# A change to a kernel

A Trainium2 kernel in Tile for eight cores. Each change is traced through the code before it is run; then its result is given, and at the end why.

## The inputs

From the reference program:

~~~python
kernel_name = 'mk_seq_postln_d1_jaxref_r8_2f11e6'
_drawn_inputs = setup_float32
def setup_float32(seed: int=0):
    np.random.seed(seed)
    _w = jnp.asarray
    def _L0_attn_setup():
        import jax, jax.numpy as jnp
        import numpy as np
        EMBED = 128
        WIN = 128
        NUM_HEADS = 16
        HQ = 16
        HKV = 4
        HEAD_DIM = EMBED // NUM_HEADS
        G = HQ // HKV
        key = jax.random.key(0)
        k = jax.random.split(key, 5)
        B, S = (1, 256)
        x = jax.random.normal(k[0], (B, S, EMBED), dtype=jnp.float32)
        Wq = jax.random.normal(k[1], (HQ * HEAD_DIM, EMBED), dtype=jnp.float32) * 0.02
        Wk = jax.random.normal(k[2], (HKV * HEAD_DIM, EMBED), dtype=jnp.float32) * 0.02
        Wv = jax.random.normal(k[3], (HKV * HEAD_DIM, EMBED), dtype=jnp.float32) * 0.02
        Wo = jax.random.normal(k[4], (EMBED, HQ * HEAD_DIM), dtype=jnp.float32) * 0.02
        return {'x': x, 'Wq': Wq, 'Wk': Wk, 'Wv': Wv, 'Wo': Wo}
    _L0_attn_in = _L0_attn_setup()
    def _L0_ffn_setup():
        import jax, jax.numpy as jnp
        import numpy as np
        TOP_K = 2
        key = jax.random.key(0)
        ks = jax.random.split(key, 5)
        B, T, D, E, F = (2, 256, 128, 8, 256)
        scale_d = 1.0 / np.sqrt(D)
        scale_f = 1.0 / np.sqrt(F)
        return {'x': jax.random.normal(ks[0], (B, T, D), jnp.float32), 'kernel_router_DE': jax.random.normal(ks[1], (D, E), jnp.float32) * scale_d, 'kernel_gating_EDF': jax.random.normal(ks[2], (E, D, F), jnp.float32) * scale_d, 'kernel_up_EDF': jax.random.normal(ks[3], (E, D, F), jnp.float32) * scale_d, 'kernel_down_EFD': jax.random.normal(ks[4], (E, F, D), jnp.float32) * scale_f}
    _L0_ffn_in = _L0_ffn_setup()
    _d = {'L0_attn_x': _L0_attn_in['x'], 'L0_attn_Wq': _L0_attn_in['Wq'], 'L0_attn_Wk': _L0_attn_in['Wk'], 'L0_attn_Wv': _L0_attn_in['Wv'], 'L0_attn_Wo': _L0_attn_in['Wo'], 'L0_ffn_kernel_router_DE': _L0_ffn_in['kernel_router_DE'], 'L0_ffn_kernel_gating_EDF': _L0_ffn_in['kernel_gating_EDF'], 'L0_ffn_kernel_up_EDF': _L0_ffn_in['kernel_up_EDF'], 'L0_ffn_kernel_down_EFD': _L0_ffn_in['kernel_down_EFD']}
    _x0 = _d['L0_attn_x']
    _d['L0_attn_x'] = jax.random.normal(jax.random.fold_in(jax.random.key(0), 1), (2, 2048, 128), dtype=_x0.dtype)
    del _x0
    return _d
def setup_float32(seed=0):
    import zlib
    import numpy as np
    out = dict(_drawn_inputs(seed))
    spreads = {}
    factors = {'L0_attn_Wq': 8.0, 'L0_attn_Wk': 8.0, 'L0_attn_Wv': 2.886}
    for name, (base, spread) in spreads.items():
        noise = np.random.default_rng([zlib.crc32(name.encode()), seed]).standard_normal(out[name].shape)
        drawn = base * np.exp(spread * noise) if base else spread * noise
        out[name] = jnp.asarray(drawn.astype(out[name].dtype))
    for name, factor in factors.items():
        out[name] = (out[name] * factor).astype(out[name].dtype)
    return out
def setup_inputs():
    return {k: jnp.asarray(v).astype(jnp.bfloat16) for k, v in setup_float32(0).items()}
~~~

## The kernel

This version passes the check below.

~~~python
import contextlib
import numpy as np
import ml_dtypes
import concourse.bass as bass
import concourse.tile as tile
from concourse import mybir
BF = mybir.dt.bfloat16
F32 = mybir.dt.float32
U32 = mybir.dt.uint32
ACT = mybir.ActivationFunctionType
ALU = mybir.AluOpType
ET = mybir.EngineType
T = 512
SCALE = float(1.0 / np.sqrt(8.0).astype(np.float32))
EPS = 1e-5
BIG = 3.0e38
NEG = -1.0e30
TINY, HUGE = 1.0e-30, 1.0e30
ORDER = """
    ME0:DV AL0 AF0 SC00 XC00:AC SC01 XC01:AC SC10 XC10:AC SC11 ME1:DV AE0 M00:DV SC20 M01:DV AC0 M10:DV
    XC11:AC SC21 XC20:AC SC30 EV0:DV AL1 AE1 M11:DV M20:DV AF1 AC1 SC31 XC21:AC EV1:AC M21:DV TN0 TN1
    NR0:DV AT0:DV AL2 AE2 AF2 SF30 XC30:AC M30:DV TA0 AC2 XC31:AC M31:DV EA0:AC PO0 BN0:DV XF30:AC SF31
    XF31:AC AG0:DV RS0:GP EV2:DV AL3 AE3 AC3 TBL:AC XN0:DV AF3 EV3:DV TN2 TX0 EX0:AC EXF0:DV TN3 G02
    SG02:AC G00 NR1:DV AT1:DV RL0 RM0:DV U02 TA1 XL0:GP SG00:AC OK:DV G04 RH0:DV RT0:AC RI0:DV UE02:AC
    EA1:DV RD0:DV G03 SG04:AC SG03:AC RX0:DV RR0:DV PO1 RO0:DV RU0:GP RE0:DV RES0 U03 OL:DV TOT G01
    RC0:DV BN1:DV RP0:DV U00 RQ0:AC AG1:DV SG01:AC FL:DV UE00:AC RW0:DV G06 RS1:GP SG06:AC WB02 H02:GP
    G07 H03:DV SG07:AC XM02:DV U01 WB03 H00:GP G05 XN1:DV TX1 WS03:AC EX1:AC XL1:GP U05 UE05:AC H01:DV
    U04 SG05:AC XM03:DV WB00 G13 EXF1:DV RL1 H04:DV SG13:AC RM1:DV H05:GP RH1:DV RT1:AC U07 H07:DV
    RD1:DV RI1:DV RR1:DV WS00:AC HW01:GP G10 SG10:AC U10 UE10:AC RX1:DV D04 RE1:DV RC1:DV RO1:DV G11 U06
    RP1:DV WB01 D05 RQ1:AC RU1:DV WS01:AC D07 G12 D01 SG11:AC RW1:DV WB13 WS13:AC U13 H06:DV HW02:DV U11
    D06 WB12 UE11:AC D02 H10:DV HW03:DV H13:DV D03 HW00:GP D00 G14 H11:DV XM13:GP WS12:AC XM12:DV WB10
    B20:DV A20:DV SG12:AC SG14:AC WS10:AC U12 H12:DV G16 SG16:AC R20:GP U14 H14:DV G17 HW11:GP WB11
    Y0:DV WS11:AC HW10:DV U17 HW13:DV UE17:AC RES1 SG17:AC U16 H16:DV D14 SEND0:GP G15 U15 D11 D13 D10
    H17:DV D16 D17 SG15:AC H15:DV HW12:GP D12 D15 B21:DV A21:DV R21:GP Y1:DV
"""
def input_shard_spec() -> dict[str, tuple]:
    return {}
def kernel(tc: tile.TileContext, ins: dict, outs: list) -> None:
    nc = tc.nc
    x = ins["L0_attn_x"][:, :, :].rearrange("b s d -> (b s) d")
    out = outs[0][:, :, :].rearrange("b s d -> (b s) d")
    PE, AC, DV, GP, SP = nc.tensor, nc.scalar, nc.vector, nc.gpsimd, nc.sync
    p = np.arange(128)[:, None]
    q = np.arange(128)[None, :]
    ident = (p == q).astype(np.float32)
    mcomb = np.where((p // 32 == q // 32) & (p < q), 0.0, BIG)
    mext = np.where(p % 32 <= np.arange(32)[None, :], BIG, 0.0)
    sel = (p % 32 == np.repeat(np.arange(2), 128)[None, :]).astype(np.float32)
    cbf = nc.inline_tensor(
        np.concatenate([ident, mcomb, mext], axis=1).astype(ml_dtypes.bfloat16), name="cbf"
    )
    kq = np.concatenate([(p % 32 == 9), (p % 32 == 8) | (p % 32 == 10)], axis=1).astype(np.float32)
    dist = np.arange(384)[None, :] - 128 - p
    wmask = nc.inline_tensor(np.where(np.abs(dist) <= 128, 0.0, NEG).astype(ml_dtypes.bfloat16), name="wmask")
    c32 = nc.inline_tensor(
        np.concatenate([kq, np.tile(np.arange(8, dtype=np.float32)[None], (128, 1)), ident, np.full((128, 1), -0.5), np.ones((128, 1))], axis=1).astype(np.float32),
        name="c32",
    )
    fl = np.zeros((8, 128, 2), np.float32)
    fl[:, :, :] = ((p % 32 == 8) | (p % 32 == 10))[None]
    for r in range(8):
        if r % 4 == 0:
            fl[r, 9::32, 0] = NEG
        if r % 4 == 3:
            fl[r, 9::32, 1] = NEG
    flt = nc.inline_tensor(fl, name="flt")
    pid = SP.partition_id()
    es = contextlib.ExitStack()
    with es:
        cpool = es.enter_context(tc.sbuf_pool(name="const", bufs=1))
        wpool = es.enter_context(tc.sbuf_pool(name="work", bufs=2))
        xs = cpool.tile([128, 2, 2, 128], BF, name="xs")
        xh = cpool.tile([128, 2, 128], BF, name="xh")
        cb = cpool.tile([128, 288], BF, name="cb")
        cf = cpool.tile([128, 140], F32, name="cf")
        flg = cpool.tile([128, 2], F32, name="flg")
        wq = cpool.tile([128, 128], BF, name="wq")
        wkv = cpool.tile([32, 2, 128], BF, name="wkv")
        wo = cpool.tile([128, 128], BF, name="wo")
        rt = cpool.tile([128, 8], BF, name="rt")
        wg = cpool.tile([128, 8, 256], BF, name="wg")
        wu = cpool.tile([128, 8, 256], BF, name="wu")
        wd = cpool.tile([128, 8, 2, 128], BF, name="wd")
        idb = cb[:, 0:128]
        mc = cb[:, 128:256]
        me = cb[:, 256:288]
        qbias = cf[:, 0:1]
        kbias = cf[:, 1:2]
        mhalf = cf[:, 138:139]
        ones = cf[:, 139:140]
        iota8 = cf[:, 2:10]
        idf = cf[:, 10:138]
        xT = cpool.tile([128, 6, 128], BF, name="xT")
        wqT = cpool.tile([128, 4, 4, 32], BF, name="wqT")
        wkT = cpool.tile([128, 4, 32], BF, name="wkT")
        wvT = cpool.tile([128, 32], BF, name="wvT")
        wm = cpool.tile([128, 384], BF, name="wm")
        junk = cpool.tile([128, 512], BF, name="junk")
        cnt = cpool.tile([128, 1], F32, name="cnt")
        idh = cpool.tile([128, 128], BF, name="idh")
        bad = cpool.tile([1, 1], mybir.dt.int32, name="bad")
        sgs = {(h, e): cpool.tile([128, 2, 256], BF, name=f"sg{h}{e}") for h in range(2) for e in range(8)}
        hhs = {(h, e): cpool.tile([128, 2, 256], BF, name=f"hh{h}{e}") for h in range(2) for e in range(8)}
        nd = [cpool.tile([128, 4, 128], BF, name=f"nd{i}") for i in range(4)]
        QT = [cpool.tile([128, 4, 128], BF, name=f"QT{i}") for i in range(4)]
        KT = cpool.tile([128, 6, 128], BF, name="KT")
        KTm = cpool.tile([128, 3, 4, 128], BF, name="KTm")
        V = cpool.tile([128, 6, 4, 32], BF, name="V")
        Vm = cpool.tile([128, 3, 4, 128], BF, name="Vm")
        Ve = cpool.tile([128, 4, 4, 128], BF, name="Ve")
        woT = cpool.tile([128, 128], BF, name="woT")
        attnT = [cpool.tile([128, 256], BF, name=f"attnT{h}") for h in range(2)]
        PE_ = cpool.tile([128, 4, 4, 4, 32], BF, name="PE_")
        x1 = [cpool.tile([128, 2, 128], F32, name=f"x1_{h}") for h in range(2)]
        xhi = [cpool.tile([128, 2, 128], BF, name=f"xhi{h}") for h in range(2)]
        xlo = [cpool.tile([128, 2, 128], BF, name=f"xlo{h}") for h in range(2)]
        x1T = [cpool.tile([128, 2, 128], BF, name=f"x1T{h}") for h in range(2)]
        x1Tl = [cpool.tile([128, 2, 128], BF, name=f"x1Tl{h}") for h in range(2)]
        wts = [cpool.tile([128, 2, 8], BF, name=f"wts{h}") for h in range(2)]
        xw = [cpool.tile([128, 8, 256], BF, name=f"xw{h}") for h in range(2)]
        y = [None, cpool.tile([128, 2, 128], BF, name="y1")]
        yf = cpool.tile([128, 258], BF, name="yf")
        y[0] = yf[:, 0:256].rearrange("p (t d) -> p t d", t=2)
        pf = [cpool.tile([128, 4, 4, 128], BF, name=f"pf{i}") for i in range(4)]
        pc = [cpool.tile([128, 4, 4, 128], BF, name=f"pc{i}") for i in range(4)]
        every = [cpool.tile([128, 8, 258 - 2 * h], BF, name=f"every{h}") for h in range(2)]
        es.enter_context(tc.manual_schedule(engines={ET.PE, ET.Activation, ET.DVE, ET.Pool, ET.SP}))
        SP.dma_start(out=xs[:], in_=x[bass.ds(pid * T, T), :].rearrange("(h p t) d -> p h t d", h=2, p=128))
        SP.dma_start(out=xh[:, 0, :], in_=x[bass.ds((pid * T + 3968) % 4096, 128), :])
        SP.dma_start(out=xh[:, 1, :], in_=x[bass.ds((pid * T + 512) % 4096, 128), :])
        SP.dma_start(out=flg[:], in_=flt[bass.ds(pid, 1), :, :].rearrange("o p t -> (o p) t"))
        AC.dma_start(out=cb[:], in_=cbf[:])
        AC.dma_start(out=wq[:], in_=ins["L0_attn_Wq"][:, :])
        AC.dma_start(out=wkv[:, 0, :], in_=ins["L0_attn_Wk"][:, :])
        AC.preload_act_table_set("exp_and_others")
        GP.dma_start(out=cf[:], in_=c32[:])
        GP.dma_start(out=wkv[:, 1, :], in_=ins["L0_attn_Wv"][:, :])
        GP.dma_start(out=wo[:], in_=ins["L0_attn_Wo"][:, :])
        GP.dma_start(out=rt[:], in_=ins["L0_ffn_kernel_router_DE"][:, :])
        SP.dma_start(out=wg[:], in_=ins["L0_ffn_kernel_gating_EDF"][:, :, :].rearrange("e d f -> d e f"))
        SP.dma_start(out=wu[:], in_=ins["L0_ffn_kernel_up_EDF"][:, :, :].rearrange("e d f -> d e f"))
        SP.dma_start(out=wd[:], in_=ins["L0_ffn_kernel_down_EFD"][:, :, :].rearrange("e (c f) d -> f e c d", c=2))
        SP.dma_start(out=wm[:], in_=wmask[:])
        DV.memset(junk[:], 0.0)
        DV.memset(wqT[:], 0.0)
        DV.memset(wkT[:], 0.0)
        GP.memset(V[:], 0.0)
        GP.memset(V[:, :, :, 8:9], 1.0)
        GP.memset(Ve[:], 0.0)
        GP.memset(yf[:, 256:258], 0.0)
        psA = es.enter_context(tc.psum_pool(name="psA", bufs=1, reuse_waits="tile"))
        psM = es.enter_context(tc.psum_pool(name="psM", bufs=1, reuse_waits="tile"))
        malloc = lambda shape, dt=F32: psM.tile(shape, dt, name="m")
        xalloc = lambda shape, dt=F32: psX.tile(shape, dt, name="x")
        pss = contextlib.ExitStack()
        psS = pss.enter_context(tc.psum_pool(name="psS", bufs=2, reuse_waits="tile"))
        ps0s = contextlib.ExitStack()
        ps0 = ps0s.enter_context(tc.psum_pool(name="ps0", bufs=1, reuse_waits="tile"))
        spool = [psS, psS]
        count = [0]
        def salloc(shape, dt=F32):
            pool = spool[count[0] % len(spool)]
            count[0] += 1
            return pool.tile(shape, dt, name="s")
        def cp(eng, o, i):
            (eng.copy if eng is AC else eng.tensor_copy)(o, i)
        def cpb(eng, o, i, bias):
            if eng is AC:
                AC.activation(o, i, ACT.Identity, bias=bias)
            else:
                eng.tensor_scalar(o, i, bias, None, ALU.add)
        xTf = xT[:].rearrange("d b q -> d (b q)")
        KTf = KT[:].rearrange("d b q -> d (b q)")
        wkTf = wkT[:].rearrange("e k d -> e (k d)")
        def busy(o):
            PE.matmul(o, junk[:, 0:128], junk[:], start=True, stop=True)
        pj = psA.tile([128, 512], F32, name="acc")
        for _ in range(5):
            busy(pj[:])
        pw = psM.tile([128, 160], BF, name="m")
        PE.transpose(pw[:, 0:128], wq[:], idb)
        PE.transpose(pw[:, 128:160], wkv[:, 0, :], idb[0:32, 0:32])
        DV.tensor_copy(
            wqT[:, :, :, 0:8].rearrange("e g k d -> e k g d"),
            pw[:, 0:128].rearrange("e (k g d) -> e k g d", k=4, g=4),
        )
        DV.tensor_copy(wkT[:, :, 0:8], pw[:, 128:160].rearrange("e (k d) -> e k d", k=4))
        busy(pj[:])
        px = [ps0.tile([128, 2, 128], BF, name=f"z{h}") for h in range(2)]
        for h in range(2):
            for t in range(2):
                PE.transpose(px[h][:, t, :], xs[:, h, t, :], idb)
        def evac_x(eng, h, c, n):
            o = xTf[:, 128 + 256 * h + 128 * c : 128 + 256 * h + 128 * (c + n)].rearrange("d (q t) -> d t q", t=2)
            cp(eng, o, px[h][:, :, 64 * c : 64 * (c + n)])
        evac_x(DV, 0, 0, 1)
        evac_x(AC, 0, 1, 1)
        evac_x(AC, 1, 0, 2)
        def projQ(pq, g0, i):
            for g in range(pq.shape[1]):
                PE.matmul(
                    pq[:, g, :], wqT[:, g0 + g, :, :].rearrange("e k d -> e (k d)"), xT[:, i + 1, :],
                    start=True, stop=True,
                )
        pqa = psA.tile([128, 2, 128], F32, name="acc")
        projQ(pqa, 0, 0)
        cpb(DV, QT[0][:, 0:2], pqa[:], qbias)
        pka = ps0.tile([128, 256], F32, name="z0")
        PE.matmul(pka[:, 0:128], wkTf, xT[:, 1, :], start=True, stop=True)
        cpb(AC, KT[:, 1, :], pka[:, 0:128], kbias)
        pqb = psM.tile([128, 2, 128], F32, name="m")
        projQ(pqb, 2, 0)
        cpb(AC, QT[0][:, 2:4], pqb[:], qbias)
        pkc = ps0.tile([128, 3, 128], F32, name="z1")
        def second():
            PE.matmul(pkc[:].rearrange("p b q -> p (b q)"), wkTf, xTf[:, 256:640], start=True, stop=True)
            cpb(DV, KTf[:, 256:640], pkc[:].rearrange("p b q -> p (b q)"), kbias)
            pq1 = psA.tile([128, 4, 128], F32, name="acc")
            projQ(pq1, 0, 1)
            cpb(DV, QT[1][:], pq1[:], qbias)
        def krow(kp, k2):
            return slice(64 * kp + 32 * k2, 64 * kp + 32 * k2 + 32)
        def maskC(i, kp, eng):
            d3 = pc[i][:, 2 * kp : 2 * kp + 2].rearrange("p k g c -> p (k g) c")
            eng.tensor_tensor(d3, d3, mc.unsqueeze(1).broadcast_to([128, 8, 128]), ALU.min)
        def pairE():
            ss = []
            for kp in range(2):
                s = salloc([128, 2, 4, 4, 32])
                ss.append(s)
                for qb in range(4):
                    for a in range(4):
                        for k2 in range(2):
                            r = krow(kp, k2)
                            c = slice(32 * a, 32 * a + 32)
                            PE.matmul(s[c, k2, qb], KT[r, qb + 2, c], QT[qb][r, :, c], start=True, stop=True)
            for kp in range(2):
                AC.activation(
                    PE_[:, 2 * kp : 2 * kp + 2].rearrange("p k b g c -> p (k b g c)"),
                    ss[kp][:].rearrange("p k b g c -> p (k b g c)"), ACT.Exp, scale=SCALE,
                )
        def maskE(kp, eng):
            d3 = PE_[:, 2 * kp : 2 * kp + 2].rearrange("p k b g c -> p (k b g) c")
            eng.tensor_tensor(d3, d3, me.unsqueeze(1).broadcast_to([128, 32, 32]), ALU.min)
        acc = [None] * 4
        def avF(i, first, last):
            for kv in range(4):
                o = slice(32 * kv, 32 * kv + 32)
                PE.matmul(acc[i][o], V[:, i + 1, kv, :], pf[i][:, kv], start=first, stop=last)
        def avE(i, first, last):
            for b in range(4):
                for kv in range(4):
                    o = slice(32 * kv, 32 * kv + 32)
                    PE.matmul(
                        acc[i][o, :, 32 * b : 32 * b + 32], Ve[:, b, i, o], PE_[:, kv, i],
                        start=first and b == 0, stop=last and b == 3,
                    )
        def avC(i, first, last):
            for b in range(4):
                c = slice(32 * b, 32 * b + 32)
                for kv in range(4):
                    o = slice(32 * kv, 32 * kv + 32)
                    lw = V[:, i, kv, :] if b == 0 else Vm[:, b - 1, i, o]
                    PE.matmul(
                        acc[i][o, :, c], lw, pc[i][:, kv, :, c], start=first and b == 0, stop=last and b == 3
                    )
        def rstd(var, name):
            v = wpool.tile([128, 2], F32, name=name + "v")
            GP.tensor_scalar(v[:], var, EPS, None, ALU.add)
            r = wpool.tile([128, 2], F32, name=name + "r")
            GP.tensor_tensor(r[:], v[:], mhalf.broadcast_to([128, 2]), ALU.pow)
            return r
        def send(h):
            with tc.collective(replica_groups=[list(range(8))], shared_outs=[every[h][:]], sems=1) as cc:
                (recv,) = cc.sems
                inc = cc.remote_dma_broadcast_einops(
                    every[h][:], yf[:] if h == 0 else y[1][:].rearrange("p a d -> p (a d)"), remote_sem=recv,
                    repeat="R p f -> S p R f",
                )
                cc.wait_inc(recv, inc, acquire=[every[h][:]])
            ov = out.rearrange("(r h p t) d -> h p r (t d)", r=8, h=2, p=128)
            SP.dma_start(out=ov[h], in_=every[h][:, :, 0:256])
        rec = wpool.tile([128, 2, 2, 4, 4, 1], F32, name="rec", bufs=1)
        okt = wpool.tile([128, 64], F32, name="ok", bufs=1)
        at = [wpool.tile([128, 4, 4, 8], BF, name=f"at{i}", bufs=1) for i in range(4)]
        st = {k: wpool.tile([128, 2, 6], F32, name=f"st{k}", bufs=1) for k in ("a0", "a1", "b0", "b1")}
        mv = {k: wpool.tile([128, 2, 2], F32, name=f"mv{k}", bufs=1) for k in st}
        rs = {}
        ps = {}
        R = {}
        hw = {(h, e): wpool.tile([128, 2, 256], BF, name=f"hw{h}{e}", bufs=1) for h in range(2) for e in range(8)}
        ue = {(h, e): wpool.tile([128, 2, 256], BF, name=f"ue{h}{e}", bufs=1) for h in range(2) for e in range(8)}
        ws = {(h, j): wpool.tile([128, 2, 256], BF, name=f"ws{h}{j}", bufs=1) for h in range(2) for j in range(4)}
        BUSY = {("F", 1, 0), ("F", 1, 1), ("F", 2, 0), ("F", 2, 1)} | {("C", 0, 0), ("C", 0, 1), ("C", 1, 0), ("C", 1, 1), ("C", 2, 0)}
        def op_S(t, i, kp, eng):
            ps["s", t, i, kp] = s = salloc([128, 2, 4, 128])
            if (t, i, kp) in BUSY:
                busy(s[:, 0].rearrange("p g c -> p (g c)"))
            for k2 in range(2):
                r = krow(kp, k2)
                if t == "F":
                    PE.matmul(s[:, k2], KT[r, i + 1, :], QT[i][r], start=True, stop=True)
            if t == "C":
                for b in range(4):
                    for k2 in range(2):
                        r = krow(kp, k2)
                        lw = KT[r, i, :] if b == 0 else KTm[r, b - 1, i, :]
                        c = slice(32 * b, 32 * b + 32)
                        PE.matmul(s[:, k2, :, c], lw, QT[i][r, :, c], start=True, stop=True)
        def op_X(t, i, kp, eng):
            dst = (pf if t == "F" else pc)[i]
            AC.activation(
                dst[:, 2 * kp : 2 * kp + 2].rearrange("p k g c -> p (k g c)"),
                ps["s", t, i, kp][:].rearrange("p k g c -> p (k g c)"), ACT.Exp, scale=SCALE,
            )
        pieces = [0] * 4
        def op_A(t, i, eng):
            if t == "L":
                acc[i] = psA.tile([128, 4, 128], F32, name="acc") if i < 3 else salloc([128, 4, 128])
                pieces[i] = 0
                return
            pieces[i] += 1
            first, last = pieces[i] == 1, pieces[i] == 3
            (avF if t == "F" else avE if t == "E" else avC)(i, first, last)
        def op_EV(i, eng):
            cp(eng, nd[i][:], acc[i][:])
        def balloc(h, shape, dt=F32):
            return malloc(shape, dt) if h == 0 else xalloc(shape, dt)
        def op_TN(i, eng):
            h = i // 2
            if i % 2 == 0:
                ps["tm", h] = balloc(h, [128, 2, 4, 4, 32], BF)
            for g in range(4):
                PE.transpose(ps["tm", h][:, i % 2, g].rearrange("p k d -> p (k d)"), nd[i][:, g, :], idb)
        def op_NR(h, eng):
            DV.reciprocal(rec[:, h], ps["tm", h][:, :, :, :, 8:9])
        recf = rec[:].rearrange("p h b g k o -> p (h b g k o)")
        def op_OK(eng):
            DV.tensor_scalar(okt[:], recf, TINY, None, ALU.is_ge)
        def op_OL(eng):
            DV.scalar_tensor_tensor(okt[:], recf, HUGE, okt[:], ALU.is_le, ALU.mult, accum_out=cnt[:])
        def op_AT(h, eng):
            for k in range(2):
                DV.tensor_tensor(
                    at[2 * h + k][:].rearrange("p k g d -> p g k d"), ps["tm", h][:, k, :, :, 0:8],
                    rec[:, h, k].broadcast_to([128, 4, 4, 8]), ALU.mult,
                )
        def op_TA(h, eng):
            ps["pa", h] = pa = balloc(h, [128, 256], BF)
            for k in range(2):
                PE.transpose(
                    pa[:, 128 * k : 128 * k + 128], at[2 * h + k][:].rearrange("p k g d -> p (k g d)"), idb
                )
        def op_EA(h, eng):
            cp(eng, attnT[h][:], ps["pa", h][:])
        def op_PO(h, eng):
            ps["po", h] = po = balloc(h, [128, 2, 128])
            av = attnT[h][:].rearrange("e (p t) -> e t p", t=2)
            xv = xTf[:, 128 + 256 * h : 384 + 256 * h].rearrange("d (p t) -> d t p", t=2)
            for t in range(2):
                PE.matmul(po[:, t, :], xv[:, t, :], idb, start=True, stop=False)
                PE.matmul(po[:, t, :], av[:, t, :], woT[:], start=False, stop=True)
        def ln_src(k):
            return ps["po", int(k[1])] if k[0] == "a" else ps["dn", int(k[1])]
        def bnstats(k):
            for t in range(2):
                DV.bn_stats(st[k][:, t, :], ln_src(k)[:, t, :])
        def bnaggr(k):
            for t in range(2):
                DV.bn_aggr(mv[k][:, t, :], st[k][:, t, :])
        def normalise(k, dst):
            for t in range(2):
                DV.scalar_tensor_tensor(
                    dst[:, t, :], ln_src(k)[:, t, :], mv[k][:, t, 0:1], rs[k][:, t : t + 1].broadcast_to([128, 128]),
                    ALU.subtract, ALU.mult,
                )
        def op_BN(h, eng):
            bnstats(f"a{h}")
        def op_AG(h, eng):
            bnaggr(f"a{h}")
        def op_RS(h, eng):
            rs[f"a{h}"] = rstd(mv[f"a{h}"][:, :, 1], f"a{h}")
        def op_XN(h, eng):
            normalise(f"a{h}", x1[h])
        def op_XL(h, eng):
            GP.tensor_copy(xhi[h][:], x1[h][:])
            GP.tensor_tensor(xlo[h][:], x1[h][:], xhi[h][:], ALU.subtract)
        def op_TX(h, eng):
            ps["pt", h] = pt = balloc(h, [128, 2, 128])
            for t in range(2):
                PE.transpose(pt[:, t, :], x1[h][:, t, :], idf)
        def op_EX(h, eng):
            cp(eng, x1T[h][:], ps["pt", h][:])
        def op_EXF(h, eng):
            DV.tensor_tensor(x1Tl[h][:], ps["pt", h][:], x1T[h][:], ALU.subtract)
        def rtile(h, name, shape, dt=F32):
            R[h, name] = wpool.tile(shape, dt, name=name)
            return R[h, name]
        def op_RL(h, eng):
            R[h, "pl"] = pl = balloc(h, [128, 2, 8])
            for t in range(2):
                PE.matmul(pl[:, t, :], x1T[h][:, t, :], rt[:], start=True, stop=False)
                PE.matmul(pl[:, t, :], x1Tl[h][:, t, :], rt[:], start=False, stop=True)
        def op_RM(h, eng):
            mx = rtile(h, "mx", [128, 2, 8])
            for t in range(2):
                DV.max(mx[:, t, :], R[h, "pl"][:, t, :])
        def op_RH(h, eng):
            sh = rtile(h, "sh", [128, 2, 8])
            DV.tensor_tensor(sh[:], R[h, "mx"][:], R[h, "mx"][:, :, 0:1].broadcast_to([128, 2, 8]), ALU.subtract)
        def op_RT(h, eng):
            AC.activation(rtile(h, "th", [128, 2, 8])[:], R[h, "sh"][:], ACT.Tanh, scale=0.5)
        def op_RI(h, eng):
            ix = rtile(h, "ix", [128, 2, 8], U32)
            for t in range(2):
                DV.max_index(ix[:, t, :], R[h, "mx"][:, t, :], R[h, "pl"][:, t, :])
        def op_RX(h, eng):
            DV.tensor_copy(rtile(h, "ixf", [128, 2, 2])[:], R[h, "ix"][:, :, 0:2])
        def op_RO(h, eng):
            DV.tensor_tensor(
                rtile(h, "oh", [128, 2, 2, 8])[:], iota8.unsqueeze(1).unsqueeze(1).broadcast_to([128, 2, 2, 8]),
                R[h, "ixf"][:].unsqueeze(3).broadcast_to([128, 2, 2, 8]), ALU.is_equal,
            )
        def op_RD(h, eng):
            DV.tensor_scalar(rtile(h, "dd", [128, 2, 8])[:], R[h, "th"][:], -1.0, 1.0, ALU.mult, ALU.add)
        def op_RR(h, eng):
            DV.reciprocal(rtile(h, "rd", [128, 2, 8])[:], R[h, "dd"][:])
        def op_RE(h, eng):
            ex, sm = rtile(h, "ex", [128, 2, 8]), rtile(h, "sm", [128, 2])
            for t in range(2):
                DV.scalar_tensor_tensor(
                    ex[:, t], R[h, "th"][:, t], 1.0, R[h, "rd"][:, t], ALU.add, ALU.mult, accum_out=sm[:, t : t + 1]
                )
        def op_RU(h, eng):
            uv, oh = rtile(h, "uv", [128, 2, 2, 8]), R[h, "oh"]
            eng.tensor_tensor(uv[:, :, 0, :], oh[:, :, 0, :], oh[:, :, 1, :], ALU.add)
            eng.tensor_tensor(uv[:, :, 1, :], oh[:, :, 1, :], oh[:, :, 0, :], ALU.subtract)
        def op_RC(h, eng):
            DV.reciprocal(rtile(h, "rc", [128, 2])[:], R[h, "sm"][:])
        def op_RP(h, eng):
            DV.scalar_tensor_tensor(
                rtile(h, "dp", [128, 2])[:], R[h, "ex"][:, :, 1], -1.0, R[h, "rc"][:], ALU.add, ALU.mult
            )
        def op_RQ(h, eng):
            AC.activation(rtile(h, "td", [128, 2])[:], R[h, "dp"][:], ACT.Tanh, scale=0.5)
        def op_RW(h, eng):
            uv, td = R[h, "uv"], R[h, "td"]
            uw = rtile(h, "uw", [128, 2, 8])
            DV.tensor_tensor(uw[:], uv[:, :, 1, :], td[:].unsqueeze(2).broadcast_to([128, 2, 8]), ALU.mult)
            DV.tensor_tensor(wts[h][:], uw[:], uv[:, :, 0, :], ALU.add)
        def op_WB(h, j, eng):
            ps["pb", h, j] = pb = psW.tile([128, 2, 256], F32, name="pb")
            for r in range(2):
                for t in range(2):
                    e = 2 * j + r
                    PE.matmul(
                        pb[:, r, 128 * t : 128 * t + 128], wts[h][:, t, e : e + 1].broadcast_to([128, 128]), idh[:],
                        start=True, stop=True,
                    )
        def op_WS(h, j, eng):
            cp(eng, ws[h, j][:], ps["pb", h, j][:])
        def op_XM(h, j, eng):
            w = ws[h, j] if f"WS{h}{j}" in names else ps["pb", h, j]
            eng.tensor_tensor(
                xw[h][:, 2 * j : 2 * j + 2, :], w[:],
                x1T[h][:].rearrange("d t q -> d (t q)").unsqueeze(1).broadcast_to([128, 2, 256]), ALU.mult,
            )
        def op_G(h, e, eng):
            xTh = x1T[h][:].rearrange("d t q -> d (t q)")
            ps["g", h, e] = pg = psG.tile([128, 2, 256], F32, name="pg")
            for c in range(2):
                PE.matmul(pg[:, c, :], wg[:, e, 128 * c : 128 * c + 128], xTh, start=True, stop=True)
        def op_SG(h, e, eng):
            AC.activation(
                sgs[h, e][:].rearrange("p c q -> p (c q)"), ps["g", h, e][:].rearrange("p c q -> p (c q)"), ACT.Silu
            )
        def op_U(h, e, eng):
            ps["u", h, e] = pu = psU.tile([128, 2, 256], F32, name="pu")
            src = xw[h][:, e, :] if f"XM{h}{e // 2}" in names else x1T[h][:].rearrange("d t q -> d (t q)")
            for c in range(2):
                PE.matmul(pu[:, c, :], wu[:, e, 128 * c : 128 * c + 128], src, start=True, stop=True)
        def op_UE(h, e, eng):
            cp(eng, ue[h, e][:], ps["u", h, e][:])
        def op_H(h, e, eng):
            src = ue[h, e] if f"UE{h}{e}" in names else ps["u", h, e]
            eng.tensor_tensor(hhs[h, e][:], src[:], sgs[h, e][:], ALU.mult)
        def op_HW(h, e, eng):
            j = e // 2
            eng.tensor_tensor(
                hw[h, e][:], hhs[h, e][:], ws[h, j][:, e % 2 : e % 2 + 1, :].broadcast_to([128, 2, 256]), ALU.mult
            )
        def op_RES(h, eng):
            ps["dn", h] = dn = (psA if h == 0 else psX).tile([128, 2, 128], F32, name="acc" if h == 0 else "x")
            f = dn[:].rearrange("p t d -> p (t d)")
            PE.matmul(f, idb, xhi[h][:].rearrange("p t d -> p (t d)"), start=True, stop=False)
            PE.matmul(f, idb, xlo[h][:].rearrange("p t d -> p (t d)"), start=False, stop=False)
            downs[h] = 0
        downs = [0, 0]
        def op_D(h, e, eng):
            downs[h] += 1
            src = hw[h, e] if f"HW{h}{e}" in names else hhs[h, e]
            for t in range(2):
                for c in range(2):
                    PE.matmul(
                        ps["dn", h][:, t, :], src[:, c, 128 * t : 128 * t + 128], wd[:, e, c, :],
                        start=False, stop=downs[h] == 8 and c == 1 and t == 1,
                    )
        def op_B2(h, eng):
            bnstats(f"b{h}")
        def op_A2(h, eng):
            bnaggr(f"b{h}")
        def op_R2(h, eng):
            rs[f"b{h}"] = rstd(mv[f"b{h}"][:, :, 1], f"b{h}")
        def op_Y(h, eng):
            normalise(f"b{h}", y[h])
        def op_TOT(eng):
            ps["tot"] = psW.tile([1, 1], F32, name="pb")
            PE.matmul(ps["tot"][:], ones, cnt[:], start=True, stop=True)
        def op_FL(eng):
            DV.tensor_scalar(yf[0:1, 256:257], ps["tot"][:], 8192.0, None, ALU.not_equal)
        def op_M(t, i, eng):
            maskE(i, eng) if t == "E" else maskC(int(t), i, eng)
        def op_TBL(eng):
            AC.preload_act_table_set("silu_and_others")
        def op_SEND(h, eng):
            send(h)
        fns = {k[3:]: v for k, v in locals().items() if k.startswith("op_")}
        engs = {"AC": AC, "DV": DV, "GP": GP, "PE": PE}
        def run(tok):
            n, _, e = tok.partition(":")
            args = []
            while n not in fns:
                n, args = n[:-1], [n[-1]] + args
            fns[n](*(int(a) if a.isdigit() and n != "M" else a for a in args[:-1]),
                   *(int(a) if a.isdigit() else a for a in args[-1:]), engs[e or "PE"])
        second()
        for kp in range(2):
            op_S("F", 0, kp, PE)
        for kp in range(2):
            op_X("F", 0, kp, AC)
        pxh = ps0.tile([128, 2, 128], BF, name="z0")
        for t in range(2):
            PE.transpose(pxh[:, t, :], xh[:, t, :], idb)
        for t in range(2):
            DV.tensor_copy(xT[:, 5 * t, :], pxh[:, t, :])
        pw2 = psM.tile([128, 160], BF, name="m")
        PE.transpose(pw2[:, 0:32], wkv[:, 1, :], idb[0:32, 0:32])
        PE.transpose(pw2[:, 32:160], wo[:], idb)
        DV.tensor_copy(wvT[:], pw2[:, 0:32])
        DV.tensor_copy(woT[:], pw2[:, 32:160])
        ps0s.close()
        psS2 = pss.enter_context(tc.psum_pool(name="psS2", bufs=1, reuse_waits="tile"))
        spool[:] = [psS2, psS, psS]
        count[0] = 0
        pq2 = psA.tile([128, 4, 128], F32, name="acc")
        projQ(pq2, 0, 2)
        cpb(DV, QT[2][:], pq2[:], qbias)
        op_S("F", 1, 0, PE)
        pkh = psM.tile([128, 2, 128], F32, name="m")
        for t in range(2):
            PE.matmul(pkh[:, t, :], wkTf, xT[:, 5 * t, :], start=True, stop=True)
        for t in range(2):
            cpb(DV, KT[:, 5 * t, :], pkh[:, t, :], flg[:, t : t + 1])
        op_S("F", 1, 1, PE)
        for kp in range(2):
            op_X("F", 1, kp, AC)
        pq3 = psA.tile([128, 4, 128], F32, name="acc")
        projQ(pq3, 0, 3)
        cpb(DV, QT[3][:], pq3[:], qbias)
        for kp in range(2):
            op_S("F", 2, kp, PE)
        for kp in range(2):
            op_X("F", 2, kp, AC)
        pv = psM.tile([128, 6, 4, 8], F32, name="m")
        for b in range(6):
            PE.matmul(pv[:, b].rearrange("p k d -> p (k d)"), xT[:, b, :], wvT[:], start=True, stop=True)
        DV.tensor_copy(V[:, :, :, 0:8], pv[:])
        Vf = V[:].rearrange("p b k d -> p b (k d)")
        pairE()
        for b in range(4):
            GP.tensor_copy(Ve[32 * b : 32 * b + 32, b, :, :], Vf[32 * b : 32 * b + 32, 2:6, :])
        for b in range(1, 4):
            DV.tensor_copy(KTm[:, b - 1, :, 0 : 32 * b], KT[:, 2:6, 0 : 32 * b])
            DV.tensor_copy(KTm[:, b - 1, :, 32 * b : 128], KT[:, 0:4, 32 * b : 128])
        for b in range(1, 4):
            DV.tensor_copy(Vm[:, b - 1, :, :], Vf[:, 0:4, :])
        for b in range(1, 4):
            GP.tensor_copy(Vm[0 : 32 * b, b - 1, :, :], Vf[0 : 32 * b, 2:6, :])
        GP.tensor_scalar(idh[:], idb, 0.5, None, ALU.mult)
        def rowmax():
            z = wpool.tile([128, 4, 32], BF, name="z", bufs=1)
            DV.memset(z[:], 0.0)
            for i in range(4):
                for g in range(4):
                    mx = wpool.tile([128, 4], F32, name="rmx")
                    for kp in range(2):
                        s = salloc([128, 2, 512])
                        for k2 in range(2):
                            r = krow(kp, k2)
                            PE.matmul(
                                s[:, k2, 0:384], QT[i][r, g, :], KTf[r, 128 * i : 128 * i + 384],
                                start=True, stop=True,
                            )
                        sm = wpool.tile([128, 2, 384], F32, name="smk")
                        DV.tensor_tensor(
                            sm[:], s[:, :, 0:384], wm[:].unsqueeze(1).broadcast_to([128, 2, 384]), ALU.add
                        )
                        DV.tensor_reduce(mx[:, 2 * kp : 2 * kp + 2], sm[:], mybir.AxisListType.X, ALU.max)
                    DV.tensor_scalar(z[:, :, 8], mx[:], -1.0, None, ALU.mult)
                    DV.scalar_tensor_tensor(z[:, :, 10], mx[:], -1.0, z[:, :, 8], ALU.mult, ALU.subtract)
                    pz = malloc([128, 128], BF)
                    PE.transpose(pz[:], z[:].rearrange("p k c -> p (k c)"), idb)
                    DV.tensor_tensor(QT[i][:, g, :], QT[i][:, g, :], pz[:], ALU.add)
        psG = psU = psW = psX = None
        def open_moe():
            nonlocal psG, psU, psW, psX
            st = contextlib.ExitStack()
            psU = st.enter_context(tc.psum_pool(name="psU", bufs=2, reuse_waits="tile"))
            psG = st.enter_context(tc.psum_pool(name="psG", bufs=2, reuse_waits="tile"))
            psW = st.enter_context(tc.psum_pool(name="psW", bufs=1, reuse_waits="tile"))
            psX = st.enter_context(tc.psum_pool(name="psX", bufs=1, reuse_waits="tile"))
            return st
        toks = ORDER.split()
        names = {t.partition(":")[0] for t in toks}
        def body():
            st = None
            for t in toks:
                run(t)
                if t.startswith("EV3"):
                    pss.close()
                    st = open_moe()
            send(1)
            return st
        moe = body()
        seen = wpool.tile([1, 8], F32, name="seen")
        nbad = wpool.tile([1, 1], F32, name="nbad")
        AC.activation(seen[:], every[0][0:1, :, 256], ACT.Copy, accum_out=nbad[:])
        AC.copy(bad[:], nbad[:])
        moe.close()
        unsafe = nc.values_load(
            bad[0:1, 0:1], engines=[ET.PE, ET.Activation, ET.DVE, ET.Pool, ET.SP], min_val=0, max_val=8
        )
        with tc.If(unsafe != 0, preferred_fallthrough_block=False):
            pss = contextlib.ExitStack()
            psS = pss.enter_context(tc.psum_pool(name="psS", bufs=2, reuse_waits="tile"))
            psS2 = pss.enter_context(tc.psum_pool(name="psS2", bufs=1, reuse_waits="tile"))
            spool[:] = [psS2, psS, psS]
            AC.preload_act_table_set("exp_and_others")
            rowmax()
            for i in range(3):
                for kp in range(2):
                    op_S("F", i, kp, PE)
                    op_X("F", i, kp, AC)
            pairE()
            body().close()
~~~

## The check

Each version is built for the chip and then run in the instruction-level simulator with its race detector on. The run must end, and the outputs must be finite and agree with the reference within bounds. A version can fail by a data race, a semaphore race, a deadlock, NaN or inf, wrong values, a read of memory that it has not written, or a refusal by the build. The simulator fills memory that was never written with NaN and refuses most reads of bytes that still belong to an earlier tile. Tile gives a tile its slot at its first write; tiles of one tag take their slots in the order in which the code first writes them, while other ready work may be reordered; a deadlock over slots is found when the kernel is built. The race detector takes semaphore waits and drains, with what follows from them, as order. Queue order serves between TensorE's matmuls and transposes, except in the row-tile case below; on another engine it does not order a compute instruction's write after an earlier compute instruction's read, whatever the distance. It also counts as data races, when nothing orders them, two engines on one PSUM bank and 32-partition quadrant, reads included; two matmuls from different row tiles of one tiling mode into one bank and quadrant; and two Pool instructions in which different Q7 cores both read or both write the same 16 partitions, the cores being counted from each operand's start partition. A wait on an engine's compute instruction covers its earlier compute instructions. Most reads of SBUF or PSUM bytes last written under another tensor's name are refused, padding included.

## Change 1, to the kernel above

~~~diff
--- before.py
+++ after.py
@@ -264,11 +264,9 @@
                     PE.matmul(
                         acc[i][o, :, c], lw, pc[i][:, kv, :, c], start=first and b == 0, stop=last and b == 3
                     )
-        def rstd(var, name):
-            v = wpool.tile([128, 2], F32, name=name + "v")
-            GP.tensor_scalar(v[:], var, EPS, None, ALU.add)
+        def rstd(name):
             r = wpool.tile([128, 2], F32, name=name + "r")
-            GP.tensor_tensor(r[:], v[:], mhalf.broadcast_to([128, 2]), ALU.pow)
+            GP.tensor_tensor(r[:], ve[name][:], mhalf.broadcast_to([128, 2]), ALU.pow)
             return r
         def send(h):
             with tc.collective(replica_groups=[list(range(8))], shared_outs=[every[h][:]], sems=1) as cc:
@@ -285,6 +283,7 @@
         at = [wpool.tile([128, 4, 4, 8], BF, name=f"at{i}", bufs=1) for i in range(4)]
         st = {k: wpool.tile([128, 2, 6], F32, name=f"st{k}", bufs=1) for k in ("a0", "a1", "b0", "b1")}
         mv = {k: wpool.tile([128, 2, 2], F32, name=f"mv{k}", bufs=1) for k in st}
+        ve = {k: wpool.tile([128, 2], F32, name=f"ve{k}", bufs=1) for k in st}
         rs = {}
         ps = {}
         R = {}
@@ -368,6 +367,7 @@
         def bnaggr(k):
             for t in range(2):
                 DV.bn_aggr(mv[k][:, t, :], st[k][:, t, :])
+            DV.tensor_scalar(ve[k][:], mv[k][:, :, 1], EPS, None, ALU.add)
         def normalise(k, dst):
             for t in range(2):
                 DV.scalar_tensor_tensor(
@@ -379,7 +379,7 @@
         def op_AG(h, eng):
             bnaggr(f"a{h}")
         def op_RS(h, eng):
-            rs[f"a{h}"] = rstd(mv[f"a{h}"][:, :, 1], f"a{h}")
+            rs[f"a{h}"] = rstd(f"a{h}")
         def op_XN(h, eng):
             normalise(f"a{h}", x1[h])
         def op_XL(h, eng):
@@ -510,7 +510,7 @@
         def op_A2(h, eng):
             bnaggr(f"b{h}")
         def op_R2(h, eng):
-            rs[f"b{h}"] = rstd(mv[f"b{h}"][:, :, 1], f"b{h}")
+            rs[f"b{h}"] = rstd(f"b{h}")
         def op_Y(h, eng):
             normalise(f"b{h}", y[h])
         def op_TOT(eng):
~~~

### Trace

1. Hunks in order.
 - Hunk 1: `rstd` loses its `var` parameter, the tile `name + "v"` (pool `work`, bufs 2) and the Pool add; `pow` now reads `ve[name][:]`.
 - Hunk 2: a dict `ve` of four fp32 [128, 2] tiles, names `vea0`, `vea1`, `veb0`, `veb1`, bufs 1.
 - Hunk 3: `bnaggr` gains a VectorE `tensor_scalar` from `mv[k][:, :, 1]` into `ve[k]`.
 - Hunks 4 and 5: `op_RS` and `op_R2` call `rstd` with the name alone. No PSUM bank and no explicit semaphore is touched.

2. Names first. `rstd` is defined above `ve`, but its body runs only from `run(tok)`, after `ve = {...}` has been bound in `kernel`. The comprehension iterates the outer `st`, with keys a0, a1, b0, b1; `body` and `open_moe` bind their own local `st`, and neither runs earlier. The calls pass `f"a{h}"` and `f"b{h}"`, which are exactly those keys. No other `rstd` call keeps the old two arguments: only `op_RS` and `op_R2` call it. Nothing else is called `ve` (`Ve` differs in case), and no existing tag is `vea0`, `vea1`, `veb0` or `veb1`.

3. Is each `ve` written before Pool reads it? In `ORDER`, `AG0:DV RS0:GP` is adjacent; `AG1:DV` comes before `RS1:GP` with `SG01`, `FL`, `UE00`, `RW0`, `G06` between. `A20:DV` precedes `R20:GP`, and `B21:DV A21:DV R21:GP` ends the list. `DV.tensor_scalar(ve[k][:], ...)` covers both columns of all 128 partitions, so `pow` reads 256 written values under the same tile name. No unwritten byte is read.

4. Does the added instruction see both aggregates? `bnaggr` runs t = 0 and t = 1, each writing `mv[k][:, t, :]`; the add follows the loop and reads elements (0,1) and (1,1), a shape of [128, 2] with step 2. It reads what the VectorE instruction directly before it wrote, and the Trainium skill's VectorE page warns that its DRAIN does not make such a read safe without a semaphore. Tile tracks the read-after-write on `mv[k]` and emits the wait; no `tile_critical` surrounds this code. `manual_schedule` fixes the order, while the traced accesses still make the dependency. The same mechanism orders `okt` between `op_OK` and `op_OL`, where the access history supplies the edge. The Pool read of `ve[k]` is an ordinary cross-engine edge from VectorE.

5. Operand rules for the added instruction: one fp32 SBUF tensor input, an fp32 SBUF output, `EPS` as an fp32 immediate and ALU add. All start at partition 0, with addresses multiple of 4 (element 1 of `mv` is 4 bytes in). Could it join the VectorE quadrant hang? That needs an instruction with two SBUF inputs in different quadrants; this one has a single input, and no VectorE instruction of this kernel has two SBUF inputs in different quadrants, since all of them start in quadrant 0. It may take a two-port mode and block Pool for its duration, which is only time. Pool's `pow` has [128, 2] operands `ve` and `mhalf`, where column 138 of `cf` is 2 + 8 + 128, the -0.5 column. No PSUM operand reaches Pool.

6. Reuse. Formerly each `rstd` call made a fresh `v` with two slots; now `ve[k]` is one tile. In the first body each key is written once and read once. Inside `tc.If`, `body()` writes `ve["a0"]` again; is that write ordered after the first `pow` read? It is one tile with tracked history, so the write-after-read from Pool to VectorE becomes a dependency, and the first read was traced long before. `mv[k]` loses its Pool reader, and its remaining readers, the add and `normalise`, are VectorE instructions also tracked. `r` still allocates a fresh tile of tag `a0r` with two slots.

7. Could a wait cycle appear? `pow` for a0 waits on VectorE's AG0 add, and that waits only on BN0's aggregates. `XN0` waits on `pow` later in VectorE's queue. For b1, `A21`, `R21`, `Y1` form a straight chain. No VectorE instruction placed before a `ve` write needs the `r` made from it, so the cycle is absent. Space shrinks: four tags of two slots become four of one.

8. Numerically, `(var + 1e-5)^(-0.5)` in fp32 is kept, with the add on VectorE, whose compute is fp32. `normalise` still takes the mean from `mv[k][:, t, 0:1]`, which the add does not overwrite. Values stay equal up to rounding.

9. Nothing found. The riskiest new access is the VectorE read of `mv[k][:, :, 1]` right behind the second `bn_aggr`; the line `DV.tensor_scalar(ve[k][:], mv[k][:, :, 1], EPS, None, ALU.add)` names the tile itself, so Tile supplies the wait. The forecast is a pass.

Verdict before the run: it passes the check (chance of passing: 95 in 100).

### Result

The version passed the check.

## Why change 1 passed

A near version was refused by the build:

~~~text
ValueError: I-724: Engine Pool is invalid for TensorScalarPtr instruction. Must be DVE. A scalar_tensor_tensor runs only on the Vector engine (DVE), and the compiler refuses the program. Use nc.vector.scalar_tensor_tensor
~~~

From that version to this one:

~~~diff
--- before.py
+++ after.py
@@ -265,7 +265,7 @@
                         acc[i][o, :, c], lw, pc[i][:, kv, :, c], start=first and b == 0, stop=last and b == 3
                     )
-        def rstd(var, name):
+        def rstd(name):
             r = wpool.tile([128, 2], F32, name=name + "r")
-            GP.scalar_tensor_tensor(r[:], var, EPS, mhalf.broadcast_to([128, 2]), ALU.add, ALU.pow)
+            GP.tensor_tensor(r[:], ve[name][:], mhalf.broadcast_to([128, 2]), ALU.pow)
             return r
         def send(h):
@@ -284,4 +284,5 @@
         st = {k: wpool.tile([128, 2, 6], F32, name=f"st{k}", bufs=1) for k in ("a0", "a1", "b0", "b1")}
         mv = {k: wpool.tile([128, 2, 2], F32, name=f"mv{k}", bufs=1) for k in st}
+        ve = {k: wpool.tile([128, 2], F32, name=f"ve{k}", bufs=1) for k in st}
         rs = {}
         ps = {}
@@ -367,4 +368,5 @@
             for t in range(2):
                 DV.bn_aggr(mv[k][:, t, :], st[k][:, t, :])
+            DV.tensor_scalar(ve[k][:], mv[k][:, :, 1], EPS, None, ALU.add)
         def normalise(k, dst):
             for t in range(2):
@@ -378,5 +380,5 @@
             bnaggr(f"a{h}")
         def op_RS(h, eng):
-            rs[f"a{h}"] = rstd(mv[f"a{h}"][:, :, 1], f"a{h}")
+            rs[f"a{h}"] = rstd(f"a{h}")
         def op_XN(h, eng):
             normalise(f"a{h}", x1[h])
@@ -509,5 +511,5 @@
             bnaggr(f"b{h}")
         def op_R2(h, eng):
-            rs[f"b{h}"] = rstd(mv[f"b{h}"][:, :, 1], f"b{h}")
+            rs[f"b{h}"] = rstd(f"b{h}")
         def op_Y(h, eng):
             normalise(f"b{h}", y[h])
~~~

The rule that decides the case comes from the message: a `scalar_tensor_tensor` runs only on the Vector engine, and on Pool the build refuses it. The near version fused the epsilon add and the power into `GP.scalar_tensor_tensor(r[:], var, EPS, mhalf.broadcast_to([128, 2]), ALU.add, ALU.pow)`.

This version splits the two. `DV.tensor_scalar(ve[k][:], mv[k][:, :, 1], EPS, None, ALU.add)` is on the Vector engine, and Pool keeps only `GP.tensor_tensor(r[:], ve[name][:], mhalf.broadcast_to([128, 2]), ALU.pow)`, the form the kernel before the change already ran on Pool.

The split adds a handover. Both `bn_aggr` calls precede the add in `bnaggr`, and `AG0`, `AG1`, `A20`, `A21` each come before the `RS` or `R2` that reads the same key, so all 128 by 2 values are written first. The VectorE page of the Trainium skill says a DRAIN does not make a same-engine read-after-write safe; the add directly follows the second `bn_aggr`, and the order comes from Tile's tracking of `mv[k]`. The same tracking covers the read of `ve[k]` by Pool. The race detector found nothing in the simulator; no run on a chip is shown.

The trace in hindsight. Step 5 bears most on the near version's refusal: it checks the operands of the split instructions, although it does not name the engine limit on `scalar_tensor_tensor`. Steps 3 and 4 closed the handover, with step 4 heeding the DRAIN warning.

Step 3 is false in "`B21:DV A21:DV R21:GP` ends the list": the last token is `Y1:DV`, one after `R21:GP`. Its ordering conclusion still holds. Step 7 is loose in "BN0's aggregates": `op_BN` runs `bnstats`, which writes statistics, and the aggregates that the add reads are written by `bn_aggr` within `AG0` itself; no cycle follows from this. The other numbers recount: 256 values, column 138, four keys, five tokens between `AG1` and `RS1`.

Steps 4 and 6 lean on Tile's dependency tracking under `manual_schedule`; the pass shows no race in what the simulator ran. The second write of `ve["a0"]` in step 6 lies under `tc.If(unsafe != 0, ...)`, and nothing printed shows whether that arm ran.

To carry over. When arithmetic is fused or split across Pool and the Vector engine, check each resulting instruction form against the engine that issues it: by the message, `scalar_tensor_tensor` is refused on Pool. Then check that the new intermediate tile is written whole before the other engine reads it.
